# A change to a kernel

A Trainium2 kernel in raw Bass. Each change is traced through the code before it is run; then its result is given, and at the end why.

## The inputs

From the reference program:

~~~python
kernel_name = 'mk_lm_tower_d2_tok_ids1024_r4_e3ac26'
~~~

The reference program's inputs, by name, type and shape:

~~~text
x: int32 [2, 1024]
L0_tok_emb_table: float32 [64, 179]
L0_tok_proj_w: float32 [77, 2112]
L0_tok_proj_b: float32 [77]
L0_tok_window: float32 [64]
L0_attn_gamma: float32 [256]
L0_attn_beta: float32 [256]
L0_attn_f_in_w: float32 [1024, 256]
L0_attn_f_conv_w: float32 [512, 1, 4]
L0_attn_f_conv_b: float32 [512]
L0_attn_f_xproj_w: float32 [48, 512]
L0_attn_f_dt_w: float32 [512, 16]
L0_attn_f_dt_b: float32 [512]
L0_attn_f_A_log: float32 [512, 16]
L0_attn_f_D: float32 [512]
L0_attn_f_out_w: float32 [256, 512]
L0_attn_b_in_w: float32 [1024, 256]
L0_attn_b_conv_w: float32 [512, 1, 4]
L0_attn_b_conv_b: float32 [512]
L0_attn_b_xproj_w: float32 [48, 512]
L0_attn_b_dt_w: float32 [512, 16]
L0_attn_b_dt_b: float32 [512]
L0_attn_b_A_log: float32 [512, 16]
L0_attn_b_D: float32 [512]
L0_attn_b_out_w: float32 [256, 512]
L0_ffn_W: float32 [256, 256]
L0_ffn_b: float32 [256]
L0_ffn_lora_down: float32 [4, 100]
L0_ffn_lora_up: float32 [50, 4]
L0_ffn_down_aux: float32 [100, 256]
L0_ffn_up_aux: float32 [256, 50]
L1_attn_wq: float32 [256, 256]
L1_attn_wk: float32 [256, 256]
L1_attn_wv: float32 [256, 256]
L1_ffn_w1: float32 [1024, 256]
L1_ffn_b1: float32 [1024]
L1_ffn_w2: float32 [256, 1024]
L1_ffn_b2: float32 [256]
~~~

## The kernel

This version passes the check below. Parts that the changes do not touch are left out, as marked.

~~~python
from contextlib import ExitStack
import concourse.bass as bass
from concourse import mybir
ALU = mybir.AluOpType
ACT = mybir.ActivationFunctionType
F32 = mybir.dt.float32
I32 = mybir.dt.int32
F16 = mybir.dt.float16
FP8 = mybir.dt.float8e4
AX_X = mybir.AxisListType.X
P = 128
BATCH, SEQ = 2, 1024
TOK = BATCH * SEQ
TILES = TOK // P
DM = 256
KD = DM // P
VOCAB = 64
NFFT = 64
FREQ = NFFT // 2 + 1
FRAMES = 1 + SEQ // NFFT
NFR = BATCH * FRAMES
EMB = int(DM * 0.7)
ENC = DM - EMB
DI = 2 * DM
MI = DI // P
NST = 16
RANK = 16
CHUNK = 512
# ... lines 29 to 34 stand in the diff
RING = UNR
AHEAD = 2
BANK = 512
FR_BANK = BANK // (2 * FREQ)
FR_BANKS = -(-NFR // FR_BANK)
LOW = RANK + 2 * NST
BIAS_ROW, ZERO_ROW = 64, 96
# ... lines 42 to 49 left out
CHUNKS = [(b, d, h) for b in range(BATCH) for d, h in ((0, 0), (0, 1), (1, 1), (1, 0))]
NCH = len(CHUNKS)
# ... lines 52 to 55 left out
def tower(nc, x, out, stop_after=None):
    g = x.__getitem__
    ctx = ExitStack()
    with ctx:
        def sb(name, shape, dt=F32, where=ctx):
            return where.enter_context(nc.sbuf_tensor(name, shape, dt))
        def sem(name):
# ... lines 63 to 72 stand in the diff
        bank = [psum[:, i, :] for i in range(8)]
        mamba = ExitStack()
        normT = sb("normT", [P, KD, TOK], where=mamba)
        in_w = sb("in_w", [P, 2, KD, 2 * DI], where=mamba)
        out_w = sb("out_w", [P, 2, MI, DM], where=mamba)
        xp_w = sb("xp_w", [P, 2, MI, LOW], where=mamba)
        row_w = sb("row_w", [ZERO_ROW + 1, 2, DI], where=mamba)
        low = sb("low", [BIAS_ROW + 1, STEP], where=mamba)
        conv_w = sb("conv_w", [P, 2, MI, 4], where=mamba)
        a_neg = sb("a_neg", [P, 2, NST, MI], where=mamba)
# ... lines 83 to 88 stand in the diff
        vocab_row = sb("vocab_row", [NFFT, VOCAB], I32, where=front)
        vocab_col = sb("vocab_col", [VOCAB, 1], where=front)
        dft = sb("dft", [NFFT, 2 * FREQ], where=front)
        dft_win = sb("dft_win", [NFFT, 2 * FREQ], where=front)
        window = sb("window", [NFFT, 1], where=front)
        frame_hot = sb("frame_hot", [NFFT, NFR, VOCAB], where=front)
        squares = sb("squares", [VOCAB, NFR, 2 * FREQ], where=front)
        mag = sb("mag", [VOCAB, NFR, FREQ], where=front)
        proj_w = sb("proj_w", [VOCAB, FREQ, ENC], where=front)
# ... lines 98 to 109 stand in the diff
        dtu_s = sb("dtu_s", [P, 2, MI, CHUNK], where=mamba)
        u_pre = sb("u_pre", [P, MI, CHUNK + 4], where=mamba)
        state = sb("state", [P, UNR, MI, CHUNK], where=mamba)
        b_bc = sb("b_bc", [P, 2, CHUNK], where=mamba)
        c_bc = sb("c_bc", [P, 2, CHUNK], where=mamba)
        carry = sb("carry", [P, NST, MI], where=mamba)
        gated = sb("gated", [P, MI, CHUNK], where=mamba)
        bc_dram = nc.dram_tensor("bc_scratch", [2, 2 * NST, CHUNK], F32, kind="Internal").ap()
        mamba.close()
        tail = ctx.enter_context(ExitStack())
        w1 = sb("w1", [P, KD, HID], where=tail)
        cos = sb("cos", [P, SEQ], where=tail)
        sin = sb("sin", [P, SEQ], where=tail)
        wq = sb("wq", [P, KD, DM], where=tail)
        wk = sb("wk", [P, KD, DM], where=tail)
        wv = sb("wv", [P, KD, DM], where=tail)
        lin_w = sb("lin_w", [P, KD, DM], where=tail)
# ... lines 127 to 144 left out
        xT = sb("xT", [P, 2, KD, CHUNK], where=tail)
        rope = sb("rope", [P, 2, 4, CHUNK], where=tail)
        qT = sb("qT", [P, BATCH, KD, SEQ], where=tail)
        kT = sb("kT", [P, BATCH, KD, SEQ], where=tail)
# ... lines 149 to 151 left out
        peak = sb("peak", [P, 2], where=tail)
        neg_peak = sb("neg_peak", [P, 2], where=tail)
        total = sb("total", [P, 2], where=tail)
        inv_total = sb("inv_total", [P, 2], where=tail)
# ... lines 156 to 161 stand in the diff
        spectrum_ready = sem("spectrum_ready")
        squared = sem("squared")
        power_ready = sem("power_ready")
        mag_ready = sem("mag_ready")
        enc_ready = sem("enc_ready")
        enc_copied = sem("enc_copied")
        hot_ready = sem("hot_ready")
        interp_ready = sem("interp_ready")
        embedded = sem("embedded")
        embed_used = sem("embed_used")
        norm_step = sem("norm_step")
        std_ready = sem("std_ready")
        eps_ready = sem("eps_ready")
        norm1_ready = sem("norm1_ready")
        norm_ready = sem("norm_ready")
        transposed = sem("transposed")
        norm_copied = sem("norm_copied")
        weights_ready = sem("weights_ready")
        a_exp = sem("a_exp")
        diag_ready = sem("diag_ready")
# ... lines 182 to 185 left out
        conv_done = sem("conv_done")
        z_tanh = sem("z_tanh")
        u_tanh = sem("u_tanh")
        z_gated = sem("z_gated")
        u_gated = sem("u_gated")
        x_projected = sem("x_projected")
        low_copied = sem("low_copied")
        bc_stored = sem("bc_stored")
        dt_projected = sem("dt_projected")
        dt_soft = sem("dt_soft")
        dt_ready = sem("dt_ready")
# ... lines 197 to 200 left out
        drive_ready = sem("drive_ready")
        scanned = sem("scanned")
        carried = sem("carried")
        weighted_ready = sem("weighted_ready")
        reduced = sem("reduced")
# ... lines 206 to 236 left out
        attended = sem("attended")
        attn_added = sem("attn_added")
        hid_done = sem("hid_done")
        hid_ready = sem("hid_ready")
# ... lines 241 to 250 stand in the diff
        def chunk_start(c):
            b, _, h = CHUNKS[c]
            return b * SEQ + h * CHUNK
        def step_at(c, j):
# ... lines 255 to 260 stand in the diff
            return sum(-(-key_banks(x) // 4) for x in range(a))
        def xt_users(eng, r):
            kind, g = ROUNDS[r]
            if kind == "lin":
                eng.wait_ge(lin_done, 2 * (g + 1))
            elif kind == "qkv":
                eng.wait_ge(v_done, 2 * (g + 1))
            else:
                eng.wait_ge(hid_done, MH * (g + 1))
        def attns_before(r):
            at_ = PLAN.index(ROUNDS[r])
            return QT * sum(1 for s in PLAN[:at_] if s[0] == "attn")
        block = ctx.enter_context(nc.Block())
# ... lines 274 to 281 stand in the diff
                sp.dma_start(dst, src).then_inc(front_loaded, 16)
            sp.dma_start(ident[:, :], g("ident")).then_inc(mamba_loaded, 16)
            sp.dma_start(affine[:, 0, :], g("gamma")).then_inc(mamba_loaded, 16)
            sp.dma_start(affine[:, 1, :], g("beta")).then_inc(mamba_loaded, 16)
            for d, n in enumerate("fb"):
                sp.dma_start(in_w[:, d, :, :], g(n + "_in_w").rearrange("(k p) n -> p k n", p=P)).then_inc(mamba_loaded, 16)
                sp.dma_start(conv_w[:, d, :, :], g(n + "_conv_w").rearrange("(m p) k -> p m k", p=P)).then_inc(mamba_loaded, 16)
                sp.dma_start(row_w[BIAS_ROW:BIAS_ROW + 1, d, :], g(n + "_conv_b")).then_inc(mamba_loaded, 16)
                sp.dma_start(xp_w[:, d, :, :], g(n + "_xproj_w").rearrange("(m p) n -> p m n", p=P)).then_inc(mamba_loaded, 16)
                sp.dma_start(row_w[0:LOW + 1, d, :], g(n + "_dt_w")).then_inc(mamba_loaded, 16)
                sp.dma_start(a_neg[:, d, :, :], g(n + "_A_log").rearrange("p (n m) -> p n m", m=MI)).then_inc(mamba_loaded, 16)
                sp.dma_start(d_skip[:, d, :], g(n + "_D")).then_inc(mamba_loaded, 16)
                sp.dma_start(out_w[:, d, :, :], g(n + "_out_w").rearrange("(m p) n -> p m n", p=P)).then_inc(mamba_loaded, 16)
            def load_state(c, j, q):
                n = UNR * j + q
                for i, (dst, loaded, used) in enumerate(((b_bc, b_loaded, drive_ready),
                                                         (c_bc, c_loaded, weighted_ready))):
                    sp.wait_ge(used, NST * c + n - 2 + 1 + AHEAD)
# ... lines 300 to 302 left out
            for c in range(NCH):
                sp.wait_ge(bc_stored, 16 * STEPS * (c + 1) + ONE)
# ... lines 305 to 309 left out
            sp.wait_ge(z_projected, STEPS * NCH)
            for dst, src in ((up_aux[:, :], g("up_aux")), (down_aux[:, :], g("down_aux")),
# ... lines 312 to 320 left out
                sp.dma_start(dst, src).then_inc(tail_early, 16)
            sp.wait_ge(resid_added, 2 * NCH)
            sp.dma_start(mask[:, :], g("mask")).then_inc(tail_late, 16)
            sp.dma_start(w2[:, :, :], g("w2").rearrange("(m p) n -> p m n", p=P)).then_inc(tail_late, 16)
            o = out.rearrange("(t p) d -> p t d", p=P)
            for h in range(TILES // 2):
                sp.wait_ge(mlp_added, h + 1)
                sp.dma_start(o[:, 2 * h:2 * h + 2, :], resid[:, 2 * h:2 * h + 2, :]).then_inc(stored, 16)
# ... lines 329 to 343 stand in the diff
                pool.wait_ge(u_gated, STEPS * c + j + 1 + ONE)
                pool.tensor_tensor(dtu_s[:, s, :, at(off, STEP)], dt_s[:, s, :, at(off, STEP)],
                                   u_s[:, s, :, at(off, STEP)], ALU.mult).then_inc(dtu_ready, 1)
            def drive(c, j, q):
                n = NST * c + UNR * j + q
                pool.wait_ge(b_loaded[q % 2], 16 * ((NST * c + q) // 2 + 1 + (UNR // 2) * j))
                pool.wait_ge(reduced, n - UNR + 1 + RING)
                pool.tensor_tensor(state[:, q, :, :], dtu_s[:, slot_of(c), :, :],
                                   b_bc[:, q % 2, :].unsqueeze(1).to_broadcast([P, MI, CHUNK]),
                                   ALU.mult).then_inc(drive_ready, 1)
# ... lines 354 to 362 left out
            for c in range(NCH):
                pool.wait_ge(dtu_ready, STEPS * (c + 1))
# ... lines 365 to 373 left out
            for r, (kind, g_) in enumerate(ROUNDS):
                if kind == "lin":
                    pool.wait_ge(tail_norm, 4 * (r + 1))
                    for t in range(4 * g_, 4 * g_ + 4):
                        pool.tensor_tensor(resid[:, t, :], resid[:, t, :], lin_b[:, :],
                                           ALU.add).then_inc(bias_added, 1)
                if kind == "lin" and g_ == 3:
                    pool.tensor_copy(w2_q[:, :, :], w2[:, :, :], saturate=False).then_inc(quantised, 1)
                if kind == "qkv":
                    b, at_ = g_ // 2, (g_ % 2) * CHUNK
                    for w, dst in enumerate((qT, kT)):
                        pool.wait_ge(rope_mul, 8 * g_ + 4 * (w + 1))
                        pool.tensor_tensor(dst[:, b, 0, at_:at_ + CHUNK], rope[:, w, 0, :], rope[:, w, 1, :],
                                           ALU.add).then_inc(rope_add, 1)
                        pool.tensor_tensor(dst[:, b, 1, at_:at_ + CHUNK], rope[:, w, 2, :], rope[:, w, 3, :],
                                           ALU.subtract).then_inc(rope_add, 1)
        @block.tensor
        def _(pe):
            pe.wait_ge(frame_ready, 2)
            for f in range(NFR):
                k, r = divmod(f, FR_BANK)
                mm = pe.matmul(bank[k][0:VOCAB, 2 * FREQ * r:2 * FREQ * (r + 1)], frame_hot[:, f, :],
                               dft_win[:, :], start=True, stop=True)
                if r == FR_BANK - 1 or f == NFR - 1:
                    mm.then_inc(spectrum_ready, 1)
            pe.wait_ge(mag_ready, 1)
            for f in range(FREQ):
                mm = pe.matmul(bank[5][0:NFR, 0:ENC], mag[:, :, f], proj_w[:, f, :],
                               start=(f == 0), stop=(f == FREQ - 1))
# ... lines 403 to 425 stand in the diff
                for m in range(MI):
                    for k in range(KD):
                        mm = pe.matmul(dst[:, m * STEP:(m + 1) * STEP],
                                       in_w[:, d, k, first + m * P:first + (m + 1) * P],
                                       normT[:, k, at(tok, STEP)], start=(k == 0), stop=(k == KD - 1))
                return mm
            def project_u(c, j):
                pe.wait_ge(low_copied, STEPS * c + j + ONE)
                project(c, j, U_BANK, 0).then_inc(u_projected, 1)
            def project_z(c, j):
                pe.wait_ge(dt_ready, STEPS * c + j + ONE)
                project(c, j, Z_BANK, DI).then_inc(z_projected, 1)
            def convolve(c, j):
                s, d = STEPS * c + j, CHUNKS[c][1]
                pe.wait_ge(u_copied, s + 1)
                off = step_at(c, j)
                for m in range(MI):
                    pe.matmul(U_BANK[:, m * STEP:(m + 1) * STEP], row_w[BIAS_ROW:BIAS_ROW + 1, d, m * P:(m + 1) * P],
                              low[BIAS_ROW:BIAS_ROW + 1, :],
                              start=True, stop=False)
                    for k in range(4):
                        shift = k if d == 0 else 3 - k
                        mm = pe.matmul(U_BANK[:, m * STEP:(m + 1) * STEP], diag[:, m, k, :],
                                       u_pre[:, m, at(off + shift, STEP)], start=False, stop=(k == 3))
                mm.then_inc(conv_done, 1)
            def x_project(c, j):
                s, d = STEPS * c + j, CHUNKS[c][1]
                pe.wait_ge(u_gated, s + 1 + ONE)
                for m in range(MI):
                    mm = pe.matmul(U_BANK[0:LOW, 0:STEP], xp_w[:, d, m, :],
                                   u_s[:, slot_of(c), m, at(step_at(c, j), STEP)],
                                   start=(m == 0), stop=(m == MI - 1))
                mm.then_inc(x_projected, 1)
            def dt_project(c, j):
                s, d = STEPS * c + j, CHUNKS[c][1]
                pe.wait_ge(low_copied, s + 1 + ONE)
                pe.wait_ge(z_gated, s + 1 + ONE)
                for m in range(MI):
                    mm = pe.matmul(Z_BANK[:, m * STEP:(m + 1) * STEP], row_w[0:LOW + 1, d, m * P:(m + 1) * P],
                                   low[0:LOW + 1, :], start=True, stop=True)
                mm.then_inc(dt_projected, 1)
            def reduce_state(c, j, q):
                pe.wait_ge(weighted_ready, NST * c + UNR * j + q + 1 + AHEAD)
                for m in range(MI):
                    mm = pe.matmul(bank[m][:, :], ident[:, :], state[:, q, m, :],
                                   start=False, stop=False, skip_group_check=True)
                mm.then_inc(reduced, 1)
            def out_project(c):
                d = CHUNKS[c][1]
                pe.wait_ge(y_gated, MI * (c + 1))
                for w, dst in enumerate(bank[0:2]):
                    for r in range(2):
                        t = 2 * w + r
                        for m in range(MI):
# ... lines 480 to 495 stand in the diff
                    pe.matmul(bank[m][:, :], zero_row[:, 0:P], zero_row[:, 0:BANK], start=True, stop=False,
                              skip_group_check=True)
            def ahead(c, j, last):
                return (c + 2, 0) if last else (c + 1, j + 1)
            def body(c, j, first=False, last=False):
# ... lines 501 to 507 left out
                if more:
                    x_project(c + 1, j)
                reduce_state(c, j, 1)
                if more:
                    dt_project(c + 1, j)
# ... lines 513 to 517 left out
                if nc_ < NCH:
                    if last:
                        pe.wait_ge(diag_ready, nc_ // CHUNKS_PER_SEQ + 1)
# ... lines 521 to 544 left out
            for k in range(KD):
                mm = pe.matmul(bank[4][:, k * DM:(k + 1) * DM], lora2[:, k * P:(k + 1) * P], up_aux[:, :],
                               start=True, stop=True)
            mm.then_inc(lora_done, 1)
            def transpose_norm(r):
# ... lines 550 to 553 left out
                for k in range(KD):
                    for t in range(4):
                        mm = pe.transpose(bank[k][:, t * P:(t + 1) * P], norm4[:, t, k * P:(k + 1) * P], ident[:, :])
                    mm.then_inc(xt_transposed, 1)
            def token_major(dsts, x_, w_, n, done, halves=range(2)):
                for h in halves:
                    for t in range(2):
                        for k in range(n):
                            mm = pe.matmul(dsts[h][:, t * DM:(t + 1) * DM],
# ... lines 563 to 565 left out
            def attend_scores(a):
# ... lines 567 to 570 left out
                for c0 in range(0, keys, BANK):
                    n = min(BANK, keys - c0)
                    for k in range(KD):
                        mm = pe.matmul(bank[2 * (a % 2) + c0 // BANK][:, 0:n], qT[:, b, k, i * P:(i + 1) * P],
                                       kT[:, b, k, c0:c0 + n], start=(k == 0), stop=(k == KD - 1))
                mm.then_inc(scores_done, 1)
            def attend_values(a):
# ... lines 578 to 580 left out
                for h in range(-(-n // 4)):
# ... lines 582 to 584 left out
                    for t in range(4 * h, min(4 * h + 4, n)):
                        mm = pe.transpose(bank[4 + past % 2][:, (t % 4) * P:(t % 4 + 1) * P],
# ... lines 587 to 593 left out
                for t in range(n):
                    mm = pe.matmul(bank[6 + a % 2][:, 0:DM], probsT[:, a % 2, t, :], v[:, b, t, :],
# ... lines 596 to 599 left out
            for kind, g_ in PLAN:
# ... lines 601 to 614 left out
                if kind == "qkv":
# ... lines 616 to 622 left out
                    for w, weight in enumerate((wq, wk)):
                        for m in range(KD):
                            for k in range(KD):
                                mm = pe.matmul(bank[4 + 2 * w + m], weight[:, k, m * P:(m + 1) * P], x_[:, k, :],
# ... lines 627 to 640 left out
                if kind == "mlp":
# ... lines 642 to 644 left out
                    for m in range(MH):
# ... lines 646 to 650 left out
                        for k in range(KD):
                            mm = pe.matmul(bank[2 + n % 4], w1[:, k, m * P:(m + 1) * P], x_[:, k, :],
                                           start=(k == 0), stop=(k == KD - 1))
                        mm.then_inc(hid_done, 1)
# ... lines 655 to 659 left out
        def _(act):
            for k in range(FR_BANKS):
                n = min(FR_BANK, NFR - k * FR_BANK)
                act.wait_ge(spectrum_ready, k + 1)
                act.activation(squares[:, k * FR_BANK:k * FR_BANK + n, :],
                               bank[k][0:VOCAB, 0:n * 2 * FREQ].rearrange("p (f c) -> p f c", c=2 * FREQ),
# ... lines 666 to 693 stand in the diff
                    act.wait_ge(conv_done, STEPS * c)
                    act.wait_ge(u_copied, STEPS * c)
                new = u_pre[:, :, 0:3] if d == 0 else u_pre[:, :, CHUNK:CHUNK + 3]
                old = u_pre[:, :, CHUNK:CHUNK + 3] if d == 0 else u_pre[:, :, 0:3]
                act.copy(new, zeros[:, :, :] if opens_pass(c) else old).then_inc(edge_ready, 1)
            def copy_u(c, j):
                s, d = STEPS * c + j, CHUNKS[c][1]
                act.wait_ge(u_projected, s + 1)
                act.copy(u_pre[:, :, at(step_at(c, j) + (3 if d == 0 else 0), STEP)],
                         U_BANK[:, :].rearrange("p (m t) -> p m t", m=MI)).then_inc(u_copied, 1)
            def tanh_z(c, j):
                act.wait_ge(z_projected, STEPS * c + j + 1)
                act.activation(z_s[:, slot_of(c), :, at(step_at(c, j), STEP)],
                               Z_BANK[:, :].rearrange("p (m t) -> p m t", m=MI), ACT.Tanh).then_inc(z_tanh, 1)
            def tanh_u(c, j):
                act.wait_ge(conv_done, STEPS * c + j + 1)
                act.activation(u_s[:, slot_of(c), :, at(step_at(c, j), STEP)],
                               U_BANK[:, :].rearrange("p (m t) -> p m t", m=MI), ACT.Tanh).then_inc(u_tanh, 1)
            def store_step(c, j):
                act.wait_ge(low_copied, STEPS * c + j + 1 + ONE)
                act.dma_start(bc_dram[slot_of(c), :, at(step_at(c, j), STEP)],
                             low[RANK:LOW, :]).then_inc(bc_stored, 16)
            def exp_dt(c, j):
                s = STEPS * c + j
                dst = dt_s[:, slot_of(c), :, at(step_at(c, j), STEP)]
                act.wait_ge(dt_projected, s + 1 + ONE)
                act.activation(dst, Z_BANK[:, :].rearrange("p (m t) -> p m t", m=MI), ACT.Abs).then_inc(dt_soft, 1)
                act.wait_ge(dt_soft, 3 * s + 1)
                act.sem_inc(wait_carrier, 1)
                act.activation(dst, dst, ACT.Exp, scale=-1.0).then_inc(dt_soft, 1)
            def log_dt(c, j):
                s = STEPS * c + j
                dst = dt_s[:, slot_of(c), :, at(step_at(c, j), STEP)]
                act.wait_ge(dt_soft, 3 * s + 2)
                act.sem_inc(wait_carrier, 1)
                act.activation(dst, dst, ACT.Ln, bias=1.0).then_inc(dt_soft, 1)
            def decays(c, j, q):
                n = UNR * j + q
                d = CHUNKS[c][1]
                for m in range(MI):
                    act.wait_ge(scanned, MI * (NST * c + n) + m - 1 + AHEAD)
                    act.activation(decay[m % 2], dt_s[:, slot_of(c), m, :], ACT.Exp,
# ... lines 736 to 748 stand in the diff
                if more:
                    if first:
                        act.wait_ge(y_gated, MI * c)
                    tanh_u(c + 1, j)
                decays(c, j, 1)
                if more:
                    tanh_z(c + 1, j)
                decays(c, j, 2)
                if more:
                    store_step(c + 1, j)
                decays(c, j, 3)
                if more:
                    exp_dt(c + 1, j)
                if last:
                    if c + 2 < NCH:
                        open_edge(c + 2)
                        copy_u(c + 2, 0)
# ... lines 766 to 771 left out
            for c in range(NCH):
                act.wait_ge(dt_ready, STEPS * (c + 1) + ONE)
# ... lines 774 to 815 left out
            for kind, g_ in PLAN:
# ... lines 817 to 837 left out
                if kind == "mlp":
                    for m in range(MH):
# ... lines 840 to 842 left out
                        act.wait_ge(hid_done, n + 1)
                        if m == 0 and g_ >= 2:
                            act.wait_ge(mlp_done, 2 * (g_ - 1))
                        act.activation(hid_q[:, g_ % 2, m, :], bank[2 + n % 4], ACT.Relu, bias=b1[:, m:m + 1],
# ... lines 847 to 853 stand in the diff
            dve.tensor_scalar(dft_win[:, :], dft[:, :], window[:, 0:1], None, ALU.mult).then_inc(frame_ready, 1)
# ... lines 855 to 912 stand in the diff
                dve.wait_ge(z_tanh, STEPS * c + j + 1)
                z = z_s[:, slot_of(c), :, at(step_at(c, j), STEP)]
                dve.scalar_tensor_tensor(out=z, in0=z, scalar=1.0, in1=psum_step(Z_BANK), op0=ALU.add,
                                         op1=ALU.mult).then_inc(z_gated, 1)
            def gate_u(c, j):
                dve.wait_ge(u_tanh, STEPS * c + j + 1)
                u = u_s[:, slot_of(c), :, at(step_at(c, j), STEP)]
                dve.scalar_tensor_tensor(out=u, in0=u, scalar=1.0, in1=psum_step(U_BANK), op0=ALU.add,
                                         op1=ALU.mult).then_inc(u_gated, 1)
            def copy_low(c, j):
                s = STEPS * c + j
                dve.wait_ge(x_projected, s + 1)
                dve.wait_ge(dt_projected, s + ONE)
                dve.wait_ge(bc_stored, 16 * s + ONE)
                dve.tensor_copy(low[0:LOW, :], U_BANK[0:LOW, 0:STEP]).then_inc(low_copied, 1)
            def finish_dt(c, j):
                s = STEPS * c + j
                dve.wait_ge(dt_soft, 3 * s + 3)
                dt = dt_s[:, slot_of(c), :, at(step_at(c, j), STEP)]
                dve.scalar_tensor_tensor(out=dt, in0=psum_step(Z_BANK), scalar=0.0, in1=dt, op0=ALU.max,
                                         op1=ALU.add).then_inc(dt_ready, 1)
            def scan(c, j, q):
                n = UNR * j + q
                back = CHUNKS[c][1] == 1
                dve.wait_ge(drive_ready, NST * c + n + 1 + AHEAD)
                for m in range(MI):
# ... lines 939 to 943 left out
                    dve.tensor_tensor_scan(h, a, h, start, ALU.mult, ALU.add).then_inc(scanned, 1)
                dve.wait_ge(scanned, MI * (NST * c + n + 1) + AHEAD)
# ... lines 946 to 952 left out
                dve.tensor_tensor(state[:, q, :, :], state[:, q, :, :],
                                  c_bc[:, q % 2, :].unsqueeze(1).to_broadcast([P, MI, CHUNK]),
                                  ALU.mult).then_inc(weighted_ready, 1)
            def take_y(c):
                s, d = slot_of(c), CHUNKS[c][1]
                dve.wait_ge(reduced, NST * (c + 1) + RING)
                if c > 0:
                    dve.wait_ge(out_projected, 2 * c)
                for m in range(MI):
                    dve.scalar_tensor_tensor(out=gated[:, m, :], in0=u_s[:, s, m, :], scalar=d_skip[:, d, m:m + 1],
                                             in1=bank[m][:, :], op0=ALU.mult, op1=ALU.add).then_inc(y_ready, 1)
                for m in range(MI):
                    dve.wait_ge(y_ready, MI * c + m + 1)
                    dve.tensor_tensor(gated[:, m, :], gated[:, m, :], z_s[:, s, m, :], ALU.mult).then_inc(y_gated, 1)
            def add_out(c):
                for w, src in enumerate(bank[0:2]):
                    dve.wait_ge(out_projected, 2 * c + w + 1)
                    if c + w > 0:
# ... lines 971 to 980 stand in the diff
                more = c + 1 < NCH
                if first and c > 0:
                    take_y(c - 1)
                scan(c, j, 0)
                if first and c > 0:
                    add_out(c - 1)
                if more:
                    gate_u(c + 1, j)
                scan(c, j, 1)
                if more:
# ... lines 991 to 997 stand in the diff
                    finish_dt(c + 1, j)
            for c in range(NCH):
                dve.wait_ge(weighted_ready, NST * c + AHEAD)
                body(c, 0, first=True)
                with dve.Fori(1, STEPS - 1) as j:
                    body(c, j)
                body(c, STEPS - 1, last=True)
# ... lines 1005 to 1007 left out
            def tail_normalise(r):
# ... lines 1009 to 1013 left out
                for t in range(4):
                    dve.bn_stats(stats4[:, t, :], resid[:, 4 * g_ + t, :]).then_inc(tail_stats, 1)
# ... lines 1016 to 1092 left out
def constants():
# ... lines 1094 to 1097 left out
    dft = np.concatenate([np.cos(turn), np.sin(turn)], 1).astype(np.float32)
# ... lines 1099 to 1102 left out
    interp = np.zeros((NFR + 1, TOK), np.float32)
# ... lines 1104 to 1106 left out
    interp[NFR] = 1.0
# ... lines 1108 to 1118 left out
def layout(a):
# ... lines 1120 to 1124 left out
    at = np.arange(FRAMES)[:, None] * NFFT + np.arange(NFFT)[None, :]
# ... lines 1126 to 1174 left out
~~~

## The check

Each version is built for the chip and then run in the instruction-level simulator with its race detector on. The run must end, and the outputs must be finite and agree with the reference within bounds. A version can fail by a data race, a semaphore race, a deadlock, NaN or inf, wrong values, a read of memory that it has not written, or a refusal by the build. The simulator fills memory that was never written with NaN and refuses most reads of bytes that still belong to an earlier tile.

## Change 1, to the kernel above

~~~diff
--- before.py
+++ after.py
@@ -29,6 +29,8 @@
 CHUNKS_PER_SEQ = SEQ // CHUNK
 STEP = 128
 STEPS = CHUNK // STEP
+GRP = 4
+GROUPS = TILES // GRP
 UNR = 4
 EPS = 1e-5
 ONE = 1
@@ -63,10 +65,10 @@
             return ctx.enter_context(nc.semaphore(name))
         resid = sb("resid", [P, TILES, DM])
         ident = sb("ident", [P, P])
-        stats = sb("stats", [P, 2, 6])
-        meanvar = sb("meanvar", [P, 2, 2])
-        std = sb("std", [P, 2])
-        rstd = sb("rstd", [P, 2])
+        stats = sb("stats", [P, GRP, 6])
+        meanvar = sb("meanvar", [P, GRP, 2])
+        std = sb("std", [P, GRP])
+        rstd = sb("rstd", [P, GRP])
         eps = sb("eps", [P, 1])
         credits = sb("credits", [1, 16])
         psum = ctx.enter_context(nc.psum_tensor("psum", [P, 8, BANK], F32))
@@ -83,6 +85,7 @@
         d_skip = sb("d_skip", [P, 2, MI], where=mamba)
         affine = sb("affine", [P, 2, KD], where=mamba)
         zeros = sb("zeros", [P, MI, 3], where=mamba)
+        diag = sb("diag", [P, MI, 4, P], where=mamba)
         front = ExitStack()
         ids = sb("ids", [VOCAB, TOK], I32, where=front)
         frame_ids = sb("frame_ids", [NFFT, NFR], I32, where=front)
@@ -98,12 +101,11 @@
         table = sb("table", [VOCAB, EMB], where=front)
         interp = sb("interp", [NFR + 1, TOK], where=front)
         enc = sb("enc", [NFR + 1, ENC], where=front)
-        tile_hot = sb("tile_hot", [VOCAB, 2, P], where=front)
-        interp_tile = sb("interp_tile", [NFR + 1, 2, P], where=front)
-        norm1 = sb("norm1", [P, 2, DM], where=front)
-        norm2 = sb("norm2", [P, 2, DM], where=front)
+        group_hot = sb("group_hot", [VOCAB, GRP, P], where=front)
+        interp_group = sb("interp_group", [NFR + 1, GRP, P], where=front)
+        norm1 = sb("norm1", [P, GRP, DM], where=front)
+        norm2 = sb("norm2", [P, GRP, DM], where=front)
         front.close()
-        diag = sb("diag", [P, MI, 4, P], where=mamba)
         u_s = sb("u_s", [P, 2, MI, CHUNK], where=mamba)
         z_s = sb("z_s", [P, 2, MI, CHUNK], where=mamba)
         dt_s = sb("dt_s", [P, 2, MI, CHUNK], where=mamba)
@@ -156,6 +158,7 @@
         hid_q = sb("hid_q", [P, 2, MH, CHUNK], FP8, where=tail)
         mlp_q = sb("mlp_q", [P, 2, 2 * DM], F16, where=tail)
         wait_carrier = sem("wait_carrier")
+        frames_loaded = sem("frames_loaded")
         front_loaded = sem("front_loaded")
         mamba_loaded = sem("mamba_loaded")
         frame_ready = sem("frame_ready")
@@ -241,10 +244,11 @@
         mlp_done = sem("mlp_done")
         mlp_rounded = sem("mlp_rounded")
         mlp_added = sem("mlp_added")
-        FRONT_LOADS = 10
+        FRAME_LOADS, FRONT_LOADS = 4, 6
         EARLY_LOADS, LATE_LOADS = 14, 2
         MAMBA_LOADS = 3 + 2 * 8
-        WEIGHT_STEPS = 2 + 4
+        NORM_STEPS = 2 * GRP + 1
+        WEIGHT_STEPS = 4 + 2
         zero_row = row_w[ZERO_ROW:ZERO_ROW + 1, 0, :].bitcast(mybir.dt.bfloat16)
         U_BANK, Z_BANK = bank[4], bank[5]
         decay = bank[6:8]
@@ -255,6 +259,15 @@
             return j * STEP if CHUNKS[c][1] == 0 else j * -STEP + (STEPS - 1) * STEP
         def at(off, n):
             return bass.ds(off, n)
+        def build_diag(eng, c):
+            d = CHUNKS[c][1]
+            if c > 0:
+                eng.wait_ge(conv_done, STEPS * c)
+            for m in range(MI):
+                for k in range(4):
+                    ins = eng.tensor_scalar(diag[:, m, k, :], ident[:, :], conv_w[:, d, m, k:k + 1], 0.5,
+                                            ALU.mult, ALU.mult)
+            ins.then_inc(diag_ready, 1)
         def key_banks(a):
             return a % QT + 1
         def copies_before(a):
@@ -274,8 +287,9 @@
         @block.sync
         def _(sp):
             for dst, src in ((frame_ids[:, :], g("frame_ids")), (vocab_row[:, :], g("vocab_row")),
-                             (dft[:, :], g("dft")), (window[:, :], g("window")),
-                             (proj_w[:, :, :], g("proj_w")), (enc[NFR:NFR + 1, :], g("proj_b")),
+                             (dft[:, :], g("dft")), (window[:, :], g("window"))):
+                sp.dma_start(dst, src).then_inc(frames_loaded, 16)
+            for dst, src in ((proj_w[:, :, :], g("proj_w")), (enc[NFR:NFR + 1, :], g("proj_b")),
                              (ids[:, :], g("ids").to_broadcast([VOCAB, TOK])),
                              (vocab_col[:, :], g("vocab_col")),
                              (table[:, :], g("table")), (interp[:, :], g("interp"))):
@@ -329,15 +343,21 @@
             sp.wait_ge(stored, 16 * (TILES // 2))
         @block.gpsimd
         def _(pool):
-            for i, credit in enumerate((embedded, embed_used, transposed, norm_copied,
-                                        scanned, weighted_ready, drive_ready)):
+            for i, credit in enumerate((scanned, weighted_ready, drive_ready)):
                 pool.memset(credits[:, i:i + 1], 0.0).then_inc(credit, AHEAD)
-            pool.memset(credits[:, 7:8], 0.0).then_inc(reduced, RING)
-            for i, credit in enumerate((low_copied, z_gated, u_gated, dt_ready, dt_projected, bc_stored)):
-                pool.memset(credits[:, 8 + i:9 + i], 0.0).then_inc(credit, ONE)
+            pool.memset(credits[:, 3:4], 0.0).then_inc(reduced, RING)
+            for i, credit in enumerate((transposed, norm_copied, low_copied, z_gated, u_gated, dt_ready,
+                                        dt_projected, bc_stored)):
+                pool.memset(credits[:, 4 + i:5 + i], 0.0).then_inc(credit, ONE)
             pool.memset(eps[:, :], EPS).then_inc(eps_ready, 1)
             pool.memset(low[:, :], 1.0).then_inc(weights_ready, 1)
             pool.memset(zeros[:, :, :], 0.0).then_inc(weights_ready, 1)
+            pool.wait_ge(mamba_loaded, 16 * MAMBA_LOADS)
+            build_diag(pool, 0)
+            pool.tensor_scalar(in_w[:, :, :, DI:2 * DI], in_w[:, :, :, DI:2 * DI], 0.5, None,
+                               ALU.mult).then_inc(weights_ready, 1)
+            pool.wait_ge(a_exp, 1)
+            pool.tensor_scalar(a_neg[:, :, :, :], a_neg[:, :, :, :], -1.0, None, ALU.mult).then_inc(weights_ready, 1)
             def make_dtu(c, j):
                 s, off = slot_of(c), step_at(c, j)
                 pool.wait_ge(dt_ready, STEPS * c + j + 1 + ONE)
@@ -403,23 +423,27 @@
             mm.then_inc(enc_ready, 1)
             pe.wait_ge(enc_copied, 1)
             pe.wait_ge(mamba_loaded, 16 * MAMBA_LOADS)
-            with pe.Fori(0, TILES // 2) as i:
-                for p in range(2):
-                    t = 2 * i + p
-                    pe.wait_ge(hot_ready, t + 1)
-                    pe.wait_ge(interp_ready, t + 1)
-                    pe.wait_ge(embed_used, t - 1 + AHEAD)
-                    pe.matmul(bank[p][:, 0:EMB], tile_hot[:, p, :], table[:, :], start=True, stop=True)
-                    pe.matmul(bank[p][:, EMB:DM], interp_tile[:, p, :], enc[:, :],
-                              start=True, stop=True).then_inc(embedded, 1)
-                for p in range(2):
-                    t = 2 * i + p
-                    pe.wait_ge(norm_ready, t + 1)
-                    pe.wait_ge(norm_copied, t - 1 + AHEAD)
+            def embed(i):
+                pe.wait_ge(hot_ready, i + 1)
+                pe.wait_ge(interp_ready, i + 1)
+                for p in range(GRP):
+                    pe.matmul(bank[p][:, 0:EMB], group_hot[:, p, :], table[:, :], start=True, stop=True)
+                    mm = pe.matmul(bank[p][:, EMB:DM], interp_group[:, p, :], enc[:, :], start=True, stop=True)
+                mm.then_inc(embedded, 1)
+            def transpose_group(i):
+                pe.wait_ge(norm_copied, i + ONE)
+                for p in range(GRP):
+                    pe.wait_ge(norm_ready, GRP * i + p + 1)
                     for k in range(KD):
-                        mm = pe.transpose(bank[2 + p][:, k * P:(k + 1) * P], norm2[:, p, k * P:(k + 1) * P],
+                        mm = pe.transpose(bank[4 + p][:, k * P:(k + 1) * P], norm2[:, p, k * P:(k + 1) * P],
                                           ident[:, :])
-                    mm.then_inc(transposed, 1)
+                mm.then_inc(transposed, 1)
+            embed(0)
+            with pe.Fori(0, GROUPS - 1) as i:
+                pe.wait_ge(embed_used, i + 1)
+                embed(i + 1)
+                transpose_group(i)
+            transpose_group(GROUPS - 1)
             def project(c, j, dst, first):
                 d = CHUNKS[c][1]
                 tok = chunk_start(c) + step_at(c, j)
@@ -480,16 +504,20 @@
                             mm = pe.matmul(dst[:, r * DM:(r + 1) * DM], gated[:, m, t * P:(t + 1) * P],
                                            out_w[:, d, m, :], start=(m == 0), stop=(m == MI - 1))
                     mm.then_inc(out_projected, 1)
-            pe.wait_ge(norm_copied, TILES + AHEAD)
+            def project_step(c, j):
+                convolve(c, j)
+                project_z(c, j)
+                x_project(c, j)
+                dt_project(c, j)
+            pe.wait_ge(norm_copied, GROUPS + ONE)
             pe.wait_ge(weights_ready, WEIGHT_STEPS)
             pe.wait_ge(diag_ready, 1)
             pe.wait_ge(edge_ready, 1)
-            with pe.Fori(0, STEPS) as j:
-                project_u(0, j)
-                project_z(0, j)
-                convolve(0, j)
-                x_project(0, j)
-                dt_project(0, j)
+            project_u(0, 0)
+            with pe.Fori(0, STEPS - 1) as j:
+                project_step(0, j)
+                project_u(0, j + 1)
+            project_step(0, STEPS - 1)
             def open_sums(c):
                 pe.wait_ge(resid_added, 2 * c)
                 for m in range(MI):
@@ -666,28 +694,33 @@
                                ACT.Square).then_inc(squared, 1)
             act.wait_ge(power_ready, 1)
             act.activation(mag[:, :, :], mag[:, :, :], ACT.Sqrt).then_inc(mag_ready, 1)
+            act.wait_ge(front_loaded, 16 * FRONT_LOADS)
+            def cut_interp(i):
+                act.copy(interp_group[:, :, :], interp[:, at(i * GRP * P, GRP * P)].rearrange("p (t n) -> p t n", t=GRP)
+                         ).then_inc(interp_ready, 1)
+            cut_interp(0)
             act.wait_ge(mamba_loaded, 16 * MAMBA_LOADS)
-            act.wait_ge(front_loaded, 16 * FRONT_LOADS)
+            act.activation(a_neg[:, :, :, :], a_neg[:, :, :, :], ACT.Exp).then_inc(a_exp, 1)
             act.wait_ge(eps_ready, 1)
             def deviation(round_):
-                act.wait_ge(norm_step, 5 * round_ + 4)
+                act.wait_ge(norm_step, NORM_STEPS * round_ + 2 * GRP)
                 act.activation(std[:, :], meanvar[:, :, 1], ACT.Sqrt, bias=eps[:, 0:1]).then_inc(std_ready, 1)
-            with act.Fori(0, TILES // 2) as i:
-                for p in range(2):
-                    t = 2 * i + p
-                    act.wait_ge(embedded, t - 1 + AHEAD)
-                    act.copy(interp_tile[:, p, :], interp[:, at(t * P, P)]).then_inc(interp_ready, 1)
+            def copy_group(i):
+                act.wait_ge(transposed, i + 1 + ONE)
+                for k in range(KD):
+                    ins = act.activation(normT[:, k, at(i * GRP * P, GRP * P)].rearrange("p (t n) -> p t n", t=GRP),
+                                         psum[:, 4:8, k * P:(k + 1) * P],
+                                         ACT.Identity, scale=affine[:, 0, k:k + 1], bias=affine[:, 1, k:k + 1])
+                ins.then_inc(norm_copied, 1)
+            with act.Fori(0, GROUPS - 1) as i:
                 deviation(2 * i)
+                act.wait_ge(embedded, i + 1)
+                cut_interp(i + 1)
                 deviation(2 * i + 1)
-                for p in range(2):
-                    t = 2 * i + p
-                    act.wait_ge(transposed, t + 1 + AHEAD)
-                    for k in range(KD):
-                        ins = act.activation(normT[:, k, at(t * P, P)], bank[2 + p][:, k * P:(k + 1) * P],
-                                             ACT.Identity, scale=affine[:, 0, k:k + 1],
-                                             bias=affine[:, 1, k:k + 1])
-                    ins.then_inc(norm_copied, 1)
-            act.activation(a_neg[:, :, :, :], a_neg[:, :, :, :], ACT.Exp).then_inc(a_exp, 1)
+                copy_group(i)
+            deviation(2 * GROUPS - 2)
+            deviation(2 * GROUPS - 1)
+            copy_group(GROUPS - 1)
             def open_edge(c):
                 d = CHUNKS[c][1]
                 if c > 0:
@@ -736,13 +769,18 @@
                                    scale=a_neg[:, d, at(n, 1), m]).then_inc(decay_ready, 1)
             act.wait_ge(weights_ready, WEIGHT_STEPS)
             open_edge(0)
-            with act.Fori(0, STEPS) as j:
-                copy_u(0, j)
-                tanh_z(0, j)
-                tanh_u(0, j)
-                store_step(0, j)
-                exp_dt(0, j)
+            def start_step(c, j):
+                tanh_u(c, j)
+                tanh_z(c, j)
+                store_step(c, j)
+                exp_dt(c, j)
+            copy_u(0, 0)
+            with act.Fori(0, STEPS - 1) as j:
+                start_step(0, j)
+                copy_u(0, j + 1)
                 log_dt(0, j)
+            start_step(0, STEPS - 1)
+            log_dt(0, STEPS - 1)
             def body(c, j, first=False, last=False):
                 more = c + 1 < NCH
                 decays(c, j, 0)
@@ -847,7 +885,7 @@
                                        saturate=False).then_inc(hid_ready, 1)
         @block.vector
         def _(dve):
-            dve.wait_ge(front_loaded, 16 * FRONT_LOADS)
+            dve.wait_ge(frames_loaded, 16 * FRAME_LOADS)
             dve.tensor_tensor(frame_hot[:, :, :], frame_ids[:, :].unsqueeze(2).to_broadcast([NFFT, NFR, VOCAB]),
                               vocab_row[:, :].unsqueeze(1).to_broadcast([NFFT, NFR, VOCAB]),
                               ALU.is_equal).then_inc(frame_ready, 1)
@@ -855,58 +893,49 @@
             dve.wait_ge(squared, FR_BANKS)
             dve.tensor_tensor(mag[:, :, :], squares[:, :, 0:FREQ], squares[:, :, FREQ:2 * FREQ],
                               ALU.add).then_inc(power_ready, 1)
+            def find_hot(i):
+                dve.tensor_scalar(group_hot[:, :, :], ids[:, at(i * GRP * P, GRP * P)].rearrange("p (t n) -> p t n", t=GRP),
+                                  vocab_col[:, 0:1], None, ALU.is_equal).then_inc(hot_ready, 1)
+            dve.wait_ge(front_loaded, 16 * FRONT_LOADS)
+            find_hot(0)
+            dve.wait_ge(mamba_loaded, 16 * MAMBA_LOADS)
+            dve.memset(row_w[ZERO_ROW:ZERO_ROW + 1, :, :], 0.0).then_inc(weights_ready, 1)
+            conv_b = row_w[BIAS_ROW:BIAS_ROW + 1, :, :]
+            dve.tensor_scalar(conv_b, conv_b, 0.5, None, ALU.mult).then_inc(weights_ready, 1)
             dve.wait_ge(enc_ready, 1)
             dve.tensor_copy(enc[0:NFR, :], bank[5][0:NFR, 0:ENC]).then_inc(enc_copied, 1)
             def normalise(src, dst, round_, done):
-                base = 5 * round_
-                for p in range(2):
+                base = NORM_STEPS * round_
+                for p in range(GRP):
                     dve.bn_stats(stats[:, p, :], src[p]).then_inc(norm_step, 1)
-                for p in range(2):
+                for p in range(GRP):
                     dve.wait_ge(norm_step, base + (p + 1))
                     dve.sem_inc(wait_carrier, 1)
                     dve.bn_aggr(meanvar[:, p, :], stats[:, p, :]).then_inc(norm_step, 1)
                 dve.wait_ge(std_ready, round_ + 1)
                 dve.reciprocal(rstd[:, :], std[:, :]).then_inc(norm_step, 1)
-                dve.wait_ge(norm_step, base + 5)
-                for p in range(2):
+                dve.wait_ge(norm_step, base + NORM_STEPS)
+                for p in range(GRP):
                     dve.tensor_scalar(dst[p], src[p], meanvar[:, p, 0:1], rstd[:, p:p + 1], ALU.subtract,
                                       ALU.mult).then_inc(done, 1)
             def tiles_of(t, n):
                 return resid[:, at(t, n), :].rearrange("p t d -> p (t d)")
-            with dve.Fori(0, TILES // 2) as i:
-                for p in range(2):
-                    t = 2 * i + p
-                    dve.wait_ge(embedded, t - 1 + AHEAD)
-                    dve.tensor_scalar(tile_hot[:, p, :], ids[:, at(t * P, P)], vocab_col[:, 0:1], None,
-                                      ALU.is_equal).then_inc(hot_ready, 1)
-                dve.wait_ge(embedded, 2 * i + 2 + AHEAD)
-                normalise([bank[p][:, 0:DM] for p in range(2)], [norm1[:, p, :] for p in range(2)], 2 * i,
+            def norm_group(i):
+                normalise([bank[p][:, 0:DM] for p in range(GRP)], [norm1[:, p, :] for p in range(GRP)], 2 * i,
                           norm1_ready)
-                for p in range(2):
-                    dve.wait_ge(norm1_ready, 2 * i + p + 1)
-                    dve.tensor_tensor(tiles_of(2 * i + p, 1), bank[p][:, 0:DM], norm1[:, p, :],
-                                      ALU.add).then_inc(embed_used, 1)
-                dve.wait_ge(transposed, 2 * i + AHEAD)
-                normalise([norm1[:, p, :] for p in range(2)], [norm2[:, p, :] for p in range(2)], 2 * i + 1,
+                dve.wait_ge(norm1_ready, GRP * (i + 1))
+                dve.tensor_tensor(resid[:, at(i * GRP, GRP), :], psum[:, 0:GRP, 0:DM], norm1[:, :, :],
+                                  ALU.add).then_inc(embed_used, 1)
+                dve.wait_ge(transposed, i + ONE)
+                normalise([norm1[:, p, :] for p in range(GRP)], [norm2[:, p, :] for p in range(GRP)], 2 * i + 1,
                           norm_ready)
-            dve.wait_ge(mamba_loaded, 16 * MAMBA_LOADS)
-            dve.tensor_scalar(in_w[:, :, :, DI:2 * DI], in_w[:, :, :, DI:2 * DI], 0.5, None,
-                              ALU.mult).then_inc(weights_ready, 1)
-            dve.memset(row_w[ZERO_ROW:ZERO_ROW + 1, :, :], 0.0).then_inc(weights_ready, 1)
-            conv_b = row_w[BIAS_ROW:BIAS_ROW + 1, :, :]
-            dve.tensor_scalar(conv_b, conv_b, 0.5, None, ALU.mult).then_inc(weights_ready, 1)
-            dve.wait_ge(a_exp, 1)
-            dve.tensor_scalar(a_neg[:, :, :, :], a_neg[:, :, :, :], -1.0, None, ALU.mult).then_inc(weights_ready, 1)
-            dve.wait_ge(transposed, TILES + AHEAD)
-            def build_diag(c):
-                d = CHUNKS[c][1]
-                if c > 0:
-                    dve.wait_ge(conv_done, STEPS * c)
-                for m in range(MI):
-                    for k in range(4):
-                        ins = dve.tensor_scalar(diag[:, m, k, :], ident[:, :], conv_w[:, d, m, k:k + 1], 0.5,
-                                                ALU.mult, ALU.mult)
-                ins.then_inc(diag_ready, 1)
+            with dve.Fori(0, GROUPS - 1) as i:
+                dve.wait_ge(embedded, i + 1)
+                find_hot(i + 1)
+                norm_group(i)
+            dve.wait_ge(embedded, GROUPS)
+            norm_group(GROUPS - 1)
+            dve.wait_ge(transposed, GROUPS + ONE)
             def psum_step(b):
                 return b[:, :].rearrange("p (m t) -> p m t", m=MI)
             def gate_z(c, j):
@@ -971,10 +1000,9 @@
                         dve.wait_ge(resid_added, 2 * c + w)
                     r = tiles_of(chunk_start(c) // P + 2 * w, 2)
                     dve.tensor_tensor(r, r, src[:, :], ALU.add).then_inc(resid_added, 1)
-            build_diag(0)
             with dve.Fori(0, STEPS) as j:
+                gate_u(0, j)
                 gate_z(0, j)
-                gate_u(0, j)
                 copy_low(0, j)
                 finish_dt(0, j)
             def body(c, j, first=False, last=False):
@@ -991,7 +1019,7 @@
                     copy_low(c + 1, j)
                     gate_z(c + 1, j)
                 if last and c + 2 < NCH and opens_pass(c + 2):
-                    build_diag(c + 2)
+                    build_diag(dve, c + 2)
                 scan(c, j, 2)
                 scan(c, j, 3)
                 if more:
~~~

### Trace

1. Hunks in diff order.
   - Constants `GRP = 4`, `GROUPS = 4`.
   - `stats`, `meanvar`, `std`, `rstd` widened from 2 to 4.
   - `diag` moved ahead of the `front` stack.
   - `group_hot`, `interp_group`, `norm1`, `norm2` become four tiles wide.
   - New semaphore `frames_loaded`; `FRAME_LOADS, FRONT_LOADS = 4, 6`; `NORM_STEPS = 9`; `WEIGHT_STEPS = 6`.
   - `build_diag(eng, c)` made shared.
   - Sync: four loads count on `frames_loaded`, six on `front_loaded`.
   - Pool: new credits; builds `diag`, scales `in_w`, negates `a_neg`.
   - PE: `embed` on banks 0-3, `transpose_group` on banks 4-7, a skewed first chunk.
   - ACT: `cut_interp`, `copy_group`, an earlier `Exp` of `a_neg`, a skewed first chunk.
   - DVE: first wait now on `frames_loaded`; `find_hot`, `norm_group`; the `gate_u` and `gate_z` order swapped.

2. Space and aliasing. `diag` is 4·4·128·4 = 8192 bytes and was live beside `u_s` and its neighbours before too, so the later peak is unchanged. `front` grows by about 6 KiB, but ends near 62 KiB, while the buffers that replace it (`u_s`, `z_s`, `dt_s`, `dtu_s`, `u_pre`, `state` and others) sum to about 120 KiB. `diag` no longer overlaps `front`, so Pool may write it early. Closed.

3. Credits and counts. Pool gives `transposed` and `norm_copied` one each.
   - PE at i=0 waits `norm_copied` >= 1, met by the credit; ACT's first increment needs `transposed` >= 2, which needs PE past that wait.
   - DVE at i=0 waits `transposed` >= 1, and PE's increment needs `norm_ready`, which DVE gives after that wait.
   - Credit columns reach 4+7 = 11 of 16.
   - `weights_ready`: Pool gives `low`, `zeros`, `in_w`, `a_neg` (4), DVE gives the zero row and `conv_b` (2), total 6, and the waits ask for the whole total. No ambiguity.

4. Pool's new work. `pool.wait_ge(mamba_loaded, 16 * MAMBA_LOADS)` precedes `build_diag`, so `ident`, `conv_w` and `in_w` are present. All operands are in SBUF, which GpSimd may use. Its wait on `a_exp` is met by ACT after `mamba_loaded`; ACT does not need Pool's later steps before that, and `eps_ready` is incremented earlier. `diag_ready` gets Pool's 1 first; DVE's later build waits for `conv_done`, which follows PE's `diag_ready` >= 1. No cycle.

5. The split of the front loads. Does every reader of the six `front_loaded` buffers still follow that wait? The old first DVE line waited for all ten loads, so `frame_ready` carried them all to PE and ACT. Now it is `dve.wait_ge(frames_loaded, 16 * FRAME_LOADS)`, covering `frame_ids`, `vocab_row`, `dft`, `window` (64 counts). Readers one by one:
   - `ids`, `vocab_col`: `find_hot(0)` follows DVE's `front_loaded` >= 96.
   - `interp`: `cut_interp(0)` follows ACT's own wait.
   - `table`, `enc`: `embed(0)` follows `enc_copied` and `hot_ready`, both after DVE's wait.
   - `proj_w`: read by PE in `pe.matmul(bank[5][0:NFR, 0:ENC], mag[:, :, f], proj_w[:, f, :], ...`.

6. The `proj_w` reader on PE, followed backwards. PE's printed waits before it are `pe.wait_ge(frame_ready, 2)` and `pe.wait_ge(mag_ready, 1)`, with nothing between except the spectrum matmuls.
   - `mag_ready` is incremented by ACT's `Sqrt`, which waits on `power_ready`; ACT's `front_loaded` wait is placed after that instruction.
   - `power_ready` is incremented by DVE after `squared`; DVE's `front_loaded` wait comes after it, just before `find_hot(0)`.
   - `squared` follows `spectrum_ready`, which follows `frame_ready`, which follows only `frames_loaded`.
   - PE's `mamba_loaded` wait is after this loop.
   
   So no chain joins the `proj_w` DMA to the 33 matmuls. Might issue order close it, since SP issues `proj_w` fifth? The Trainium skill's page on DMA states that completion is not FIFO per issuing engine and that the ordering available is the completion semaphore. `frames_loaded` = 64 says only that its own four loads landed. `proj_w` is 64 rows of 33·77·4 = 10164 bytes, about 650 KB, far larger than the four before it. The write and the read of `proj_w` are unordered on every schedule.

7. Which symptom? The spectrum path (34 matmuls, five squares, an add, a square root) takes many microseconds, so the bytes have probably landed when PE reads, and the values would be right. Should they be late, the read would meet unwritten memory. The missing order itself exists in either case.

8. PSUM in the front. The spectrum uses banks 0-4 (FR_BANK 7, 34 frames, five banks) and the encoder bank 5. ACT's reads of 0-4 precede `mag_ready`, and DVE's read of bank 5 precedes `enc_copied`. `embed(1)` waits `embed_used` >= 1, after DVE's add from banks 0-3. `transpose_group(1)` waits `norm_copied` >= 2, after ACT's two copies. At the last, `transpose_group(3)` waits 4, met by the credit and three copies.

9. Normalising rounds. Round r: four `bn_stats`, four `bn_aggr`, one reciprocal, 9 steps. ACT waits 9r+8 and DVE waits 9r+9. Rounds run 0 to 7 over four groups and `deviation` is called for each. At i=0 ACT's `cut_interp(1)` waits `embedded` >= 1, so PE has finished with `interp_group`; `find_hot(1)` has the same wait.

10. First chunk. PE: `project_u(0,0)`, then convolve, z, x, dt, next u. ACT: `tanh_u`, `tanh_z`, store, `exp_dt`, next `copy_u`, `log_dt`. DVE: `gate_u`, `gate_z`, `copy_low`, `finish_dt`. At j=0 `project_z` takes the `dt_ready` credit; `project_u(0,1)` waits `low_copied` >= 2, given before `dt_project` needs it. `copy_u(0,1)` writes columns 131-258 and the step-0 convolution reads 0-130. No cycle or overlap.

11. Weighing. The counts, banks and orders of the regrouping hold; the loss of the wait covering `proj_w` is certain on every schedule. A race detector should report the DMA write of `proj_w` against PE's read. A read of unwritten bytes is the less likely alternative and depends on timing.

Verdict before the run: it fails with a data race (chance of passing: 4 in 100).

### Result

The version failed with a data race.

~~~text
RaceCondition: Single-core race (core 0)
READ(proj_w) without proper synchronization with prior op WRITE(proj_w) that updates front_loaded to 16, but this READ only waited on front_loaded >= 0. The prior op is SDMA packets on HWDGE queue of SP (qSPDynamicHW) engines 0,1,2,3,4,5,6,7,8,9,10,11,12,13,14,15 (#4 on engine 0).
Prior Instruction I-56 :  SP DMACopy out=[dt.float32@proj_w_set:[[2541, 64], [1, 2541]]] in=[dt.float32@in_proj_w_set:[[2541, 64], [1, 2541]]] queue=qSPDynamicHW mode=Copy oob_is_err=True cce_op=AluOpType.bypass single_packet=False ant_dge_precooked=False  update:S[front_loaded]+=16
Current Instruction I-1522 :  PE Matmult wait:S[mag_ready]>=1 out=[dt.float32@psum_set+2560:[[4096, 34], [1, 77]]] in=[dt.float32@proj_w_set:[[2541, 64], [1, 77]], dt.float32@mag_set:[[1122, 64], [33, 34]]] start_tensor_calc=True stop_tensor_calc=False tile_size=(64, 64) tile_position=(0, 0) 
~~~

## Trying a fix

Step 6 found this fault: the READ(proj_w) at I-1522 waits on mag_ready but has front_loaded >= 0, while I-56 writes proj_w under front_loaded. PE must wait for all 16 * FRONT_LOADS before the encoder loop, which keeps the spectrum path free of the six loads.

~~~diff
--- before.py
+++ after.py
@@ -417,4 +417,5 @@
                 if r == FR_BANK - 1 or f == NFR - 1:
                     mm.then_inc(spectrum_ready, 1)
+            pe.wait_ge(front_loaded, 16 * FRONT_LOADS)
             pe.wait_ge(mag_ready, 1)
             for f in range(FREQ):
~~~

SP issues exactly six loads on front_loaded, so the wait for 96 is the whole total and orders proj_w before the first encoder matmul. Those loads wait on nothing from PE, so no cycle arises. The other five buffers already have covering waits. The remaining risk is a later fault in the regrouped loops or the skewed first chunk that this stop hid; their printed counts and bank reuses hold. Chance of passing: 88 in 100.

The patched version passed the check.

The run confirms that the one wait removes the race and that no second fault was hidden behind it in the simulator; the patched version was not run on a chip. It cures the fault and keeps the early spectrum start. The encoder loop now waits for five loads besides `proj_w`. "PE must wait" is too narrow: moving ACT's `front_loaded` wait above its `Sqrt` would also give the order.

## Why change 1 failed

The deciding rule comes from the Trainium skill's DMA page: a DMA's data is ordered before a reader by its completion semaphore, and completion is not FIFO per issuing engine. Before the change, DVE's first line waited on `front_loaded` for all ten loads, and `frame_ready` and the chain after it carried that wait to PE.

On a chip. The same gap is there. The spectrum work may well outlast the load, but nothing guarantees it (not run).

The trace in hindsight. Step 6 decided it by following PE's waits backwards to `frames_loaded`. Its size holds on recounting: 33·77 = 2541 elements, 10164 bytes a row, 650496 bytes over 64 rows. The patched version differs from the failing one by one wait, so the points closed in steps 3, 4, 8, 9 and 10 met no objection in the simulator. Step 7's timing, that the bytes "have probably landed", was a guess that no run tested.

To carry over. When a load semaphore is split so that an early engine waits for fewer loads, list every reader of the loads that moved out of that wait. Check that each has its own wait, or a chain from one, because the old wait may have covered other engines transitively.
